# A change to a kernel

A Trainium2 kernel in raw Bass. Each change is traced through the code before it is run; then its result is given, and at the end why.

## The inputs

From the reference program:

~~~python
kernel_name = 'mk_adaln_d2_jaxref_r4_bd8e20'
~~~

The reference program's inputs, by name, type and shape:

~~~text
L0_attn_x: float32 [4, 1024, 256]
L0_attn_Wq: float32 [256, 256]
L0_attn_bq: float32 [256]
L0_attn_Wk: float32 [256, 256]
L0_attn_bk: float32 [256]
L0_attn_Wv: float32 [256, 256]
L0_attn_bv: float32 [256]
L0_attn_Wbeta: float32 [16, 256]
L0_attn_bbeta: float32 [16]
L0_attn_Wo: float32 [256, 256]
L0_attn_bo: float32 [256]
L0_attn_wq_conv: float32 [256, 4]
L0_attn_bq_conv: float32 [256]
L0_attn_wk_conv: float32 [256, 4]
L0_attn_bk_conv: float32 [256]
L0_attn_wv_conv: float32 [256, 4]
L0_attn_bv_conv: float32 [256]
L0_attn_norm_w: float32 [16]
L0_ffn_router_w: float32 [256, 16]
L0_ffn_wg_r: float32 [16, 256, 64]
L0_ffn_wu_r: float32 [16, 256, 64]
L0_ffn_wd_r: float32 [16, 64, 256]
L0_ffn_wg_s: float32 [2, 256, 128]
L0_ffn_wu_s: float32 [2, 256, 128]
L0_ffn_wd_s: float32 [2, 128, 256]
L0_c: float32 [4, 256]
L0_wmod: float32 [256, 1536]
L1_attn_W_in: float32 [256, 256]
L1_attn_b_in: float32 [256]
L1_attn_W_qkva: float32 [2048, 256]
L1_attn_b_qkva: float32 [2048]
L1_attn_W_y: float32 [256, 512]
L1_attn_b_y: float32 [256]
L1_attn_W_out: float32 [256, 256]
L1_attn_b_out: float32 [256]
L1_attn_h0_re: float32 [8, 32, 32]
L1_attn_h0_im: float32 [8, 32, 32]
L1_ffn_uzman_embeddings: float32 [8, 256]
L1_ffn_W1: float32 [8, 256, 1024]
L1_ffn_b1: float32 [8, 1024]
L1_ffn_W2: float32 [8, 1024, 256]
L1_ffn_b2: float32 [8, 256]
L1_ffn_onbellek_durumu: float32 [8]
L1_c: float32 [4, 256]
L1_wmod: float32 [256, 1536]
~~~

## The kernel

This version passes the check below. Parts that the changes do not touch are left out, as marked.

~~~python
from contextlib import ExitStack
import numpy as np
import concourse.bass as bass
from concourse import mybir
F32 = mybir.dt.float32
I32 = mybir.dt.int32
U32 = mybir.dt.uint32
ALU = mybir.AluOpType
ACT = mybir.ActivationFunctionType
AX = mybir.AxisListType
P = 128
B, L, D = 4, 1024, 256
KC = D // P
SEG = 128
NSEG = L // SEG
NT = B * SEG
H0, HD0, TAPS = 16, 16, 4
PAST = TAPS - 1
HC = P // HD0
E0, MID0, SHARED0 = 16, 64, 256
TILES0 = (E0 * MID0 + SHARED0) // P
SHARED_TILES = SHARED0 // P
# ... lines 23 to 25 left out
HG = 2
HP = 4
LEVELS = 7
INNER = 5
STEPS = LEVELS + 1
BLK = 32
# ... lines 32 to 34 left out
REGION = B * L + T1
TILES1 = (2 * B * L + E1 * (T1 - 1)) // T1
SLOT = 1024
SLOTS = 5
UP0_AT, DOWN0_AT = 0, TILES0 // 2
V_AT = DOWN0_AT + len(DOWN0)
QKA_AT = V_AT + 1
Y_AT = QKA_AT + 3
EXPERT_AT = Y_AT + 1
EXPERT_LOADS = [(w, e, half) for e in range(E1) for w in range(2) for half in range(2)]
LOADS = EXPERT_AT + len(EXPERT_LOADS)
STRIDE = 4096
CH = 32
ARENA = 22528
NCH = SEG // CH
SUB_STEPS = (1, 11, 15, 18, 20, 22, 24, 26, 27, 30)
GRAM_BANKS = [(4, 5, 0, 1), (2, 3, 6, 7)]
COLS = {}
def column_layout():
    at = 0
    for name, n in (("bqkv", 6), ("bqkv_conv", 6), ("w_conv", 24), ("norm_w", 1), ("bbeta", 1),
                    ("b_in", 2), ("b_qka", 12), ("b_y", 2), ("b1", E1 * HT1)):
        COLS[name] = (at, n)
        at += n
    return at
NCOLS = column_layout()
CONSTS = {}
def const_layout():
    at = 0
    for name, n in (("ident", P), ("ones16", P), ("ones", P), ("head_of", HP), ("rev16", 16), ("rev8", 8),
                    ("up8", 8), ("masks", LEVELS * 64), ("sel", ROUTED0 * P)):
        CONSTS[name] = (at, n)
        at += n
    return at
NCONST = const_layout()
ROWS = {"bo": (0, D), "b_out": (D, D), "b_v": (2 * D, 512), "cache": (2 * D + 512, E1)}
NROWS = 2 * D + 512 + E1
class Signal:
    def __init__(self, handle, stride):
        self.handle, self.stride, self.count = handle, stride, 0
def build(nc, ins, out):
    with ExitStack() as ctx:
        def sb(name, shape, dt=F32):
            return ctx.enter_context(nc.sbuf_tensor(name, shape, dt))
# ... lines 79 to 94 left out
        before = sb("before", [P, P])
# ... lines 96 to 107 left out
        def col(name, i=0):
            return cols[:, COLS[name][0] + i:COLS[name][0] + i + 1]
        def const(name):
            a, n = CONSTS[name]
            if a > CONSTS["masks"][0]:
                a -= LEVELS * 64
            return consts[:, a:a + n]
        def row(name):
            a, n = ROWS[name]
            return rows[:, a:a + n]
        ident = const("ident")
        sel = const("sel")[0:E0].rearrange("p (c j) -> p c j", c=ROUTED0)
        X = sb("X", [P, B, D])
# ... lines 121 to 130 left out
        VK = sb("VK", [P, 2, B, D])
        Kp = sb("Kp", [P, KC, B, P])
        NA = sb("NA", [P, 2, H0, B, CH])
# ... lines 134 to 143 left out
        def carve(offset, shape):
            n = int(np.prod(shape[1:]))
            flat = arena[0:shape[0], offset:offset + n]
            assert offset + n <= ARENA, (offset, n)
            names = "abcdef"[:len(shape) - 1]
            view = flat if len(shape) == 2 else flat.rearrange(
                f"p ({' '.join(names)}) -> p {' '.join(names)}",
                **{k: v for k, v in zip(names, shape[1:])})
            return view, offset + n
# ... lines 153 to 165 left out
        XX, _ = carve(14000, [P, 2, NCH, H0, HD0])
        WT, _ = carve(16048, [P, KC, NCH, SEG])
# ... lines 168 to 188 left out
        def level_table(hg, lev, r=slice(0, 2)):
            n = NT >> lev
            return TTs[hg][:, r] if lev == 0 else wide_T[:, r, NT - 2 * n:NT - n]
# ... lines 192 to 218 left out
        bank = [ctx.enter_context(nc.psum_tensor(f"bank{i}", [P, 512], F32)) for i in range(8)]
        signals = []
        def signal(name, stride=STRIDE):
            s = Signal(ctx.enter_context(nc.semaphore(name)), stride)
            signals.append(s)
            return s
# ... lines 225 to 232 left out
        started = signal("started")
        seg_open = signal("seg_open")
        passed = signal("passed")
        x_in = signal("x_in", 16)
        x_next_in = signal("x_next_in", 32)
        x_out = signal("x_out", 16)
# ... lines 239 to 245 left out
        ln_var_ok = signal("ln_var_ok")
        xn_ok = signal("xn_ok")
        px_free = signal("px_free")
        conv_ok = signal("conv_ok")
# ... lines 250 to 261 left out
        x_done = signal("x_done")
# ... lines 263 to 318 left out
        o_sq = signal("o_sq")
        ot_ok = signal("ot_ok")
        exp_ok = signal("exp_ok")
        sg_ok = signal("sg_ok")
# ... lines 323 to 353 left out
        def up(s, who=None):
            s.count += 1
            if who is not None:
                last[who] = s
            return s.handle, 1
        def up16(s):
            s.count += 16
            return s.handle, 16
        def top_up(eng, mine):
            for s in mine:
                assert s.count <= s.stride
                if s.count < s.stride:
                    eng.sem_inc(s.handle, s.stride - s.count)
                s.count = 0
        def turns(turn):
            turn(-1, False, True)
            for seg in range(NSEG - 1):
                turn(seg, True, True)
            turn(NSEG - 1, True, False)
        n_d = nc.dram_tensor("n_d", (NCH, CH, H0 * B, CH), F32, kind="Internal").ap()
        u_d = nc.dram_tensor("u_d", (2, H0 * B, 2, CH, CH), F32, kind="Internal").ap()
        h_d = nc.dram_tensor("h_d", (E1 * REGION + T1, D), F32, kind="Internal").ap()
        y_d = nc.dram_tensor("y_d", (TILES1 * T1, D), F32, kind="Internal").ap()
        x_d = nc.dram_tensor("x_d", (NSEG, P, B, D), F32, kind="Internal").ap()
        x_seg = ins["x"].rearrange("b (s p) d -> s p b d", p=SEG)
        out_seg = out.rearrange("b (s p) d -> s p b d", p=SEG)
        block = ctx.enter_context(nc.Block())
        TABLES = [(w_qkv, "w_qkv"), (w_beta, "w_beta"), (w_o, "w_o"), (w_router, "w_router"), (w_in, "w_in"),
                  (w_out, "w_out"), (w_emb, "w_emb"),
                  (cols, "cols"), (c_cols, "c_cols")]
        wmod = [arena[:, 12288 + i * KC * 1536:12288 + (i + 1) * KC * 1536].rearrange("p (k n) -> p k n", k=KC)
                for i in range(2)]
        masks = arena[:, 9216:9216 + LEVELS * 64]
        apart = arena[:, 4608:4608 + P].bitcast(I32)
        counting = arena[:, 5120:5120 + TILES1].bitcast(I32)
        @block.sync
        def _(sp):
            for t, name in TABLES:
                sp.dma_start(t[:], ins[name]).then_inc(tables_in.handle, 16)
            sp.dma_start(rows[:, :], ins["rows"].partition_broadcast(P)).then_inc(tables_in.handle, 16)
            m0, m1 = CONSTS["masks"][0], CONSTS["sel"][0]
            sp.dma_start(consts[:, 0:m0], ins["consts"][:, 0:m0]).then_inc(tables_in.handle, 16)
            sp.dma_start(consts[:, m0:], ins["consts"][:, m1:]).then_inc(tables_in.handle, 16)
            sp.dma_start(masks, ins["consts"][:, m0:m1]).then_inc(tables_in.handle, 16)
            for i in range(2):
                sp.dma_start(wmod[i], ins["wmod"][i]).then_inc(tables_in.handle, 16)
            for g in range(HG):
                for b in range(B):
                    sp.dma_start(H3[:, g, b, 1:3], ins["h0"][:, g]).then_inc(tables_in.handle, 16)
            def turn(seg, rest, nxt):
                def at(s, k):
                    return s.handle, (seg + 1) * s.stride + k
                sp.wait_ge(started.handle, (seg + 1) * 4 + 4)
                sp.sem_inc(seg_open.handle, 1)
                def load_next():
                    src = x_seg[bass.ds(seg + 2, 1)] if rest else x_seg[1:2]
                    sp.dma_start(X_next, src.rearrange("a p b d -> (a p) b d")).then_inc(*up16(x_next_in))
                if not rest:
                    sp.dma_start(X_next, x_seg[0:1].rearrange("a p b d -> (a p) b d")).then_inc(*up16(x_next_in))
                    sp.wait_ge(*at(xn_ok, 1))
                    load_next()
                def load(n):
                    if n >= SLOTS:
                        was = n - SLOTS
                        if was < DOWN0_AT:
                            free = at(up_mm, 2 * was + 2)
                        elif was < V_AT:
                            d = was - DOWN0_AT
                            free = at(down0_used, d + 1) if d + 1 < len(DOWN0) else at(res, 4)
                        elif was < QKA_AT:
                            free = at(v_mm, B)
                        elif was < Y_AT:
                            free = at(plane_mm, 4 * (was - QKA_AT + 1))
                        else:
                            free = at(y3_mm, KC)
                        sp.wait_ge(*free)
                    sp.dma_start(ring[:, n % SLOTS, :], ins["w_ring"][n]).then_inc(*up16(ring_in[n % SLOTS]))
                if rest:
                    here = x_seg[bass.ds(seg, 1)] if nxt else x_seg[NSEG - 1:NSEG]
                    sp.wait_ge(x_out.handle, (seg + 1) * x_out.stride)
                    sp.dma_start(X[:, :, :], here.rearrange("a p b d -> (a p) b d")).then_inc(*up16(x_in))
                    for n in range(SLOTS):
                        load(n)
                if nxt:
                    sp.wait_ge(*at(na_ok, 16))
                    sp.dma_start(n_d.rearrange("c s g t -> (c s) (g t)"),
                                 NA[:, 0].rearrange("p h b t -> p (h b t)")).then_inc(*up16(n_out))
                    sp.wait_ge(*at(n_out, 16))
                    for half in range(2):
                        src = n_d[2 * half:2 * half + 2].rearrange("c s g t -> g (c s) t")
                        sp.dma_start(Nsub[64 * half:64 * half + 64].rearrange("p c s t -> p (c s) t"), src)\
                            .then_inc(*up16(n_in))
                if rest:
                    for n in range(SLOTS, EXPERT_AT):
                        load(n)
                if nxt:
                    sp.wait_ge(*at(sub_ok, 1))
                    sp.dma_start(u_d.rearrange("a g c s t -> (a g) (c s t)"),
                                 Usub.rearrange("p c s t -> p (c s t)")).then_inc(*up16(u_out))
                    sp.wait_ge(*at(u_out, 16))
                    for c in range(NCH):
                        src = u_d[c // 2, :, c % 2].rearrange("g s t -> s g t")
                        sp.dma_start(NA[CH * c:CH * c + CH, 0].rearrange("p h b t -> p (h b) t"), src)\
                            .then_inc(*up16(u_in))
                if rest:
                    if nxt:
                        sp.wait_ge(*at(y3_mm, KC))
                        sp.wait_ge(*at(state_ok, HG))
                        load_next()
                    sp.wait_ge(*at(x_done, 6))
                    there = x_d[bass.ds(seg, 1)] if nxt else x_d[NSEG - 1:NSEG]
                    sp.dma_start(there.rearrange("a p b d -> (a p) b d"), X[:, :, :]).then_inc(*up16(x_out))
                    if nxt:
                        sp.wait_ge(*at(x_next_in, 16))
                sp.sem_inc(passed.handle, 1)
                top_up(sp, [x_in, x_next_in, x_out, n_out, n_in, u_out, u_in, *ring_in])
            turns(turn)
            TURNS = NSEG + 1
            sp.wait_ge(started.handle, 4 * TURNS + 4)
            sp.wait_ge(plan_ok.handle, 1)
            for e in range(E1):
                r = sp.value_load(pad_i[0:1, e:e + 1], min_val=0, max_val=E1 * REGION - T1)
                sp.dma_start(h_d[bass.ds(r, T1)].rearrange("(j p) d -> p j d", p=P), zeros).then_inc(*up16(zero_out))
            sp.dma_start(h_d[E1 * REGION:].rearrange("(j p) d -> p j d", p=P), zeros).then_inc(*up16(zero_out))
            def load_w1(i):
                e = sp.value_load(plan_i[0:1, 0, i:i + 1], min_val=0, max_val=E1 - 1)
                both = ins["w_ring"][bass.ds(e * 4 + EXPERT_AT, 2)]
                sp.dma_start(w1[:, i % 2], both.rearrange("n p c -> p n c")).then_inc(*up16(w1_in[i % 2]))
                sp.dma_start(b1[:, i % 2], ins["cols"][:, bass.ds(e * HT1 + COLS["b1"][0], HT1)])\
                    .then_inc(*up16(w1_in[i % 2]))
            def load_w2(i):
                e = sp.value_load(plan_i[0:1, 0, i:i + 1], min_val=0, max_val=E1 - 1)
                both = ins["w_ring"][bass.ds(e * 4 + EXPERT_AT + 2, 2)]
                sp.dma_start(w2[:, i % 2], both.rearrange("n p c -> p n c")).then_inc(*up16(w2_in[i % 2]))
                sp.dma_start(b2[:, i % 2], ins["b2"][bass.ds(e, 1)].rearrange("a d -> (a d)").partition_broadcast(P))\
                    .then_inc(*up16(w2_in[i % 2]))
            def load_rows(i):
                r = sp.value_load(plan_i[0:1, 1, i:i + 1], min_val=0, max_val=E1 * REGION)
                sp.dma_start(h_rows[:, i % 2], h_d[bass.ds(r, T1)].rearrange("(j p) d -> p j d", p=P))\
                    .then_inc(*up16(rows_in[i % 2]))
            def store_rows(i):
                sp.dma_start(y_d[i * T1:(i + 1) * T1].rearrange("(j p) d -> p j d", p=P), y_rows[:, i % 2])\
                    .then_inc(*up16(y_out[i % 2]))
            for i in range(2):
                load_w1(i)
            sp.wait_ge(h_out.handle, NSEG * h_out.stride)
            sp.wait_ge(zero_out.handle, 16 * (E1 + 1))
            for i in range(2):
                load_rows(i)
            for i in range(2):
                load_w2(i)
            for i in range(TILES1):
                if i + 2 < TILES1:
                    sp.wait_ge(turned.handle, i + 1)
                    load_rows(i + 2)
                    sp.wait_ge(hid1_ok.handle, 4 * (i + 1))
                    load_w1(i + 2)
                if i:
                    sp.wait_ge(y_ok.handle, i)
                    if i + 1 < TILES1:
                        load_w2(i + 1)
                    store_rows(i - 1)
            sp.wait_ge(y_ok.handle, TILES1)
            store_rows(TILES1 - 1)
            sp.wait_ge(x_out.handle, TURNS * x_out.stride)
            for s in range(3):
                sp.dma_start(x_of[:, s], x_d[s]).then_inc(*up16(x_back[s]))
            for s in range(NSEG):
                sp.wait_ge(mixed_ok.handle, s + 1)
                sp.dma_start(out_seg[s], mixed[:, s % 3]).then_inc(*up16(mixed_out[s % 3]))
                if s + 3 < NSEG:
                    sp.dma_start(x_of[:, s % 3], x_d[s + 3]).then_inc(*up16(x_back[s % 3]))
            for s in range(3):
                sp.wait_ge(mixed_out[s].handle, 16 * len(range(s, NSEG, 3)))
        @block.scalar
        def _(act):
            me = "act"
            NTAB = 16 * (len(TABLES) + 6 + HG * B)
            act.wait_ge(tables_in.handle, NTAB)
            act.activation(silu_c[:, :, :, :].rearrange("p a k b -> p (a k b)"),
                           c_cols[:, :, :, :].rearrange("p a k b -> p (a k b)"), ACT.Silu).then_inc(silu_done.handle, 1)
            act.wait_ge(emb_sum.handle, 1)
            act.activation(emb_rnorm[:, :], bank[1][:, 0:E1], ACT.Sqrt).then_inc(emb_root.handle, 1)
            act.wait_ge(emb_root.handle, 1)
            act.sem_inc(started.handle, 1)
            def turn(seg, rest, nxt):
                def at(s, k):
                    return s.handle, (seg + 1) * s.stride + k
                def settle():
                    s = last[me]
                    act.wait_ge(s.handle, (seg + 1) * s.stride + s.count)
                act.wait_ge(seg_open.handle, seg + 2)
                def norm_root(n):
                    act.wait_ge(*at(ln_var_ok, n + 1))
                    act.activation(ln_std[:, :], ln_var[:, :], ACT.Sqrt).then_inc(*up(ln_root, me))
                def norm_modulate(n, blk, which):
                    act.wait_ge(*at(ln_tr, n + 1))
                    for k in range(KC):
                        for b in range(B):
                            ins_ = act.activation(hT[:, k, b, :], bank[k][:, b * SEG:(b + 1) * SEG], ACT.Identity,
                                                  bias=shift_scale[:, blk, which, k, b:b + 1],
                                                  scale=shift_scale[:, blk, which + 1, k, b:b + 1])
                    ins_.then_inc(*up(hT_ok, me))
                def layer_norm(n, blk, which):
                    norm_root(n)
                    norm_modulate(n, blk, which)
                def delta_state():
                    act.wait_ge(*at(tx_mm, 1))
                    for j in range(NCH):
                        act.activation(XX[:, :, j].rearrange("p x h e -> p h x e"),
                                       bank[4 + j][:, :].rearrange("p (h x e) -> p h x e", h=H0, x=2), ACT.Copy)\
                            .then_inc(*up(xx_ok, me))
                    for k in range(KC):
                        act.wait_ge(*at(wt_mm, k + 1))
                        act.activation(WT[:, k].rearrange("p j t -> p (j t)"), bank[6 + k][:, :], ACT.Copy)\
                            .then_inc(*up(wt_ok, me))
                def delta_out():
                    act.wait_ge(*at(az_mm, 1))
                    for k in range(KC):
                        act.activation(Osq[:, k].rearrange("p b h e -> p (b h e)"), bank[4 + k][:, :], ACT.Square)\
                            .then_inc(*up(o_sq, me))
                    act.wait_ge(*at(o_var, 1))
                    act.activation(o_sum[:, 2], o_sum[:, 1], ACT.Sqrt).then_inc(*up(root, me))
                    for k in range(KC):
                        act.wait_ge(*at(ot_mm, k + 1))
                        act.activation(oT[:, k].rearrange("p b t -> p (b t)"), bank[2 + k][:, :], ACT.Copy)\
                            .then_inc(*up(ot_ok, me))
                if rest:
                    norm_root(0)
                if nxt:
                    if not rest:
                        layer_norm(0, 0, 0)
                    for z in range(3):
                        for k in range(KC):
                            n = z * KC + k
                            act.wait_ge(*at(proj, n + 1))
# ... lines 590 to 639 left out
                    def mag_sqrt(hg):
                        act.wait_ge(*at(mag_ok, hg + 1))
                        act.activation(t2[:, 0], t1[:, 0], ACT.Sqrt).then_inc(*up(mag_root, me))
# ... lines 643 to 716 left out
                top_up(act, [ln_root, hT_ok, px_ok, beta_ok, root, sq_ok, par_ok, k_tok_ok, v_tok_ok,
                             kpT_ok, xx_ok, wt_ok, o_sq, ot_ok, exp_ok, sg_ok, u_ok, plane_ok, mag_root,
                             hx_ok, laid, y2_ok, kt_ok, y3_ok, h_tok_ok, rt_root, rt_exp])
                act.sem_inc(started.handle, 1)
            turns(turn)
            for i in range(TILES1):
# ... lines 723 to 732 left out
        def _(dve):
            me = "dve"
            NTAB = 16 * (len(TABLES) + 6 + HG * B)
            steps = [0]
            def once(ins_):
                steps[0] += 1
                ins_.then_inc(mod_rows_taken.handle, 1)
                dve.wait_ge(mod_rows_taken.handle, steps[0])
# ... lines 741 to 762 left out
            once(dve.reciprocal(emb_rnorm[:, :], emb_rnorm[:, :]))
            dve.sem_inc(mod_cols.handle, 1)
            half_t = arena[:, 8192:8192 + 512]
            for i in range(8):
# ... lines 767 to 791 left out
            once(dve.tensor_copy(next_row[:, :], region[:, :]))
            dve.sem_inc(started.handle, 1)
            def turn(seg, rest, nxt):
                def at(s, k):
                    return s.handle, (seg + 1) * s.stride + k
                def settle():
                    s = last[me]
                    dve.wait_ge(s.handle, (seg + 1) * s.stride + s.count)
                def step(ins_):
                    ins_.then_inc(*up(dve_step, me))
                    settle()
                def norm_sums(n, rows_=X):
                    if rows_ is not X:
                        dve.wait_ge(*at(x_next_in, 16 if n in (0, 3) else 32))
                    if me in last:
                        settle()
                    for b in range(B):
                        ins_ = dve.bn_stats(ln_stats[:, b, :], rows_[:, b, :])
                    step(ins_)
                    dve.sem_inc(passed.handle, 1)
                    for b in range(B):
                        ins_ = dve.bn_aggr(ln_mv[:, b, :], ln_stats[:, b, :])
                    step(ins_)
                    dve.tensor_scalar(ln_var[:, :], ln_mv[:, :, 1], 1e-5, None, ALU.add).then_inc(*up(ln_var_ok, me))
                def norm_rows(n, rows_=X):
                    dve.wait_ge(*at(ln_root, n + 1))
                    step(dve.reciprocal(ln_rstd[:, :], ln_std[:, :]))
                    for b in range(B):
                        ins_ = dve.tensor_scalar(xn[:, b, :], rows_[:, b, :], ln_mv[:, b, 0:1], ln_rstd[:, b:b + 1],
                                                 ALU.subtract, ALU.mult)
                    ins_.then_inc(*up(xn_ok, me))
                def layer_norm(n, rows_=X):
                    norm_sums(n, rows_)
                    norm_rows(n, rows_)
                def residual(n, banks, blk, which, bias):
                    for j in range(2):
                        two = slice(2 * j, 2 * j + 2)
                        dve.wait_ge(*at(res, 2 * n + j + 1))
                        y = bank[banks[j]][:, :].rearrange("p (b d) -> p b d", b=2)
                        g = gates[:, blk, which, two]
                        if bias is None:
                            step(dve.tensor_tensor(xn[:, two], y, g, ALU.mult))
                        else:
                            step(dve.tensor_tensor(xn[:, two], y, row(bias).unsqueeze(1).to_broadcast([P, 2, D]),
                                                   ALU.add))
                            step(dve.tensor_tensor(xn[:, two], xn[:, two], g, ALU.mult))
                        dve.tensor_tensor(X[:, two], X[:, two], xn[:, two], ALU.add).then_inc(*up(x_done, me))
                dve.wait_ge(seg_open.handle, seg + 2)
                def flat4(v):
                    return v.rearrange("p k b h -> p (k b h)")
                def substitute(first, end):
                    for t in range(first, end):
                        part = sub_prod[:, :, 0:t * t].rearrange("p c (j s) -> p c j s", s=t)
                        step(dve.tensor_tensor(part, Usub[:, :, 0:t, 0:t],
                                               Nsub[:, :, t, 0:t].unsqueeze(2).to_broadcast([P, 2, t, t]), ALU.mult))
                        step(dve.tensor_reduce(Usub[:, :, 0:t, t], part, AX.X, ALU.add))
                def chunk(c):
                    q = slice(CH * c, CH * c + CH)
                    for k in range(KC):
                        dve.wait_ge(*at(ws_mm, KC * c + k + 1))
                        dve.tensor_tensor(Zc[q, k].rearrange("p j (h e) -> p j h e", e=HD0),
                                          XX[q, 0, :, k * HC:(k + 1) * HC],
                                          bank[2 + k][q, :].rearrange("p (j h e) -> p j h e", j=NCH, e=HD0), ALU.subtract)\
                           .then_inc(*up(z_ok, me))
                    for k in range(KC):
                        dve.wait_ge(*at(su_mm, KC * c + k + 1))
                        step(dve.tensor_tensor(S_add[:, k], bank[6 + k][:, :].rearrange("p (b j) -> p b j", b=B),
                                               const("ones16").unsqueeze(1).to_broadcast([P, B, P]), ALU.mult))
                        dve.tensor_tensor(S0[:, k], S0[:, k], S_add[:, k], ALU.add).then_inc(*up(s_ok, me))
                def delta_out():
                    dve.wait_ge(*at(o_sq, KC))
                    rq = flat4(norms[:, 1])
                    total, var, root_, f = [flat4(o_sum[:, i]) for i in range(4)]
                    step(dve.tensor_reduce(total, Osq.rearrange("p k b h e -> p (k b h) e"), AX.X, ALU.add))
                    step(dve.tensor_tensor(f, rq, rq, ALU.mult))
                    step(dve.tensor_tensor(total, total, f, ALU.mult))
                    dve.tensor_scalar(var, total, 1.0 / HD0, 1e-6, ALU.mult, ALU.add).then_inc(*up(o_var, me))
                    dve.wait_ge(*at(root, 2))
                    step(dve.reciprocal(f, root_))
                    step(dve.tensor_tensor(f, f, rq, ALU.mult))
                    for k in range(KC):
                        dve.tensor_tensor(On[:, k].rearrange("p b h e -> p (b h) e"),
                                          bank[4 + k][:, :].rearrange("p (g e) -> p g e", e=HD0),
                                          o_sum[:, 3, k].rearrange("p b h -> p (b h)").unsqueeze(2)
                                          .to_broadcast([P, B * HC, HD0]), ALU.mult).then_inc(*up(on_ok, me))
                if nxt:
                    if not rest:
                        layer_norm(0, X_next)
                if rest:
                    dve.wait_ge(*at(x_in, 16))
                    residual(0, (0, 1), 0, 0, "bo")
                    layer_norm(0)
                if nxt:
                    for z in range(3):
# ... lines 886 to 902 left out
                        for k in range(KC):
                            n = z * KC + k
                            dve.tensor_copy(past[:, n], PX[:, k, :, SEG:]).then_inc(*up(px_free, me))
                        dve.sem_inc(*up(conv_ok))
                    dve.wait_ge(*at(root, 1))
                    every = norms[:, :, :, :, :].rearrange("p z k b h -> p (z k b h)")
# ... lines 909 to 930 left out
                if rest:
                    def wide(v, n):
                        return v.unsqueeze(2).to_broadcast([P, B, n])
                    def pick(best, hot, scores, tie, rev, s1, s2, m):
                        n = rev.shape[-1]
                        step(dve.tensor_reduce(best, scores, AX.X, ALU.max))
                        step(dve.tensor_tensor(s1, scores, wide(best, n), ALU.is_equal))
                        if tie is not None:
                            step(dve.tensor_scalar(s1, s1, 1e30, -1e30, ALU.mult, ALU.add))
                            step(dve.tensor_tensor(s1, s1, tie, ALU.add))
                            step(dve.tensor_reduce(m, s1, AX.X, ALU.max))
                            step(dve.tensor_tensor(s1, s1, wide(m, n), ALU.is_equal))
                        step(dve.tensor_tensor(s2, s1, rev.unsqueeze(1).to_broadcast([P, B, n]), ALU.mult))
                        step(dve.tensor_reduce(m, s2, AX.X, ALU.max))
                        step(dve.tensor_tensor(hot, s2, wide(m, n), ALU.is_equal))
                    def hidden_tile(i):
                        h = hid0[:, i].rearrange("p b t -> p (b t)")
                        dve.wait_ge(*at(sg_ok, i + 1))
                        dve.wait_ge(*at(up_mm, i + 1))
                        ins_ = dve.tensor_tensor(h, sg0[:, i % 2].rearrange("p b t -> p (b t)"),
                                                 bank[3 * (i % 2) + 1][:, :], ALU.mult)
                        if i >= SHARED_TILES:
                            step(ins_)
                            ins_ = dve.tensor_tensor(h, h, bank[3 * (i % 2) + 2][:, :], ALU.mult)
                        ins_.then_inc(*up(hid0_ok, me))
# ... lines 956 to 979 left out
                    if nxt:
                        dve.wait_ge(*at(n_in, n_in.stride))
                    for i in range(SHARED_TILES, TILES0):
                        hidden_tile(i)
# ... lines 984 to 989 left out
                    if nxt:
                        substitute(SUB_STEPS[-1], CH)
                        dve.sem_inc(*up(sub_ok))
                    def values():
                        for b in range(B):
                            dve.wait_ge(*at(v_mm, b + 1))
                            step(dve.tensor_tensor(V3[:, b, :, 1:3, :].rearrange("p h r e -> p h (r e)"),
                                                   bank[4 + b][:, :].rearrange("p (h j) -> p h j", h=H1),
                                                   row("b_v").rearrange("p (h j) -> p h j", h=H1), ALU.add))
                            dve.tensor_scalar(V3[:, b, :, 0, :], V3[:, b, :, 2, :], -1.0, None, ALU.mult)\
                               .then_inc(*up(v3_ok, me))
                    flat = "p r b t -> p r (b t)"
                    def twice(v):
                        return v.unsqueeze(1).to_broadcast([P, 2, v.shape[-1]])
# ... lines 1004 to 1033 left out
                    for hg in range(HG):
# ... lines 1035 to 1059 left out
                        else:
                            dve.wait_ge(*at(zeroed, 1))
                        dve.sem_inc(passed.handle, 1)
                        take_scores(hg, 0)
                        settle()
                        for lev in range(LEVELS):
# ... lines 1066 to 1073 left out
                            def over(v):
                                return v.unsqueeze(1).unsqueeze(3).to_broadcast([P, 2, B * nb, m])
                            def tmp(t):
                                return t[:, :, 0:NT // 2].rearrange("p r (n m) -> p r n m", m=m)
# ... lines 1078 to 1087 left out
                            if lev == 0:
                                dve.wait_ge(*at(plane_ok, 6 * hg + 6))
                                dve.sem_inc(passed.handle, 1)
                            dve.tensor_tensor(tmp(u1), kk, over(Ta[:, 0]), ALU.mult).then_inc(*up(dve_step, me))
                            dve.tensor_tensor(tmp(u2), kk, over(Ta[:, 1]), ALU.mult).then_inc(*up(dve_step, me))
# ... lines 1093 to 1095 left out
                            dve.wait_ge(*at(scored, STEPS * hg + lev + 2))
                            dve.sem_inc(passed.handle, 1)
                            step(dve.tensor_tensor(q_hi, tmp(t1), tmp(t2), ALU.add))
                            dve.tensor_scalar(q_lo[:, 0], q_hi[:, 1], -1.0, None, ALU.mult).then_inc(*up(q_ready, me))
# ... lines 1100 to 1126 left out
                    def flat2(v):
                        return v.rearrange("p b e -> p (b e)")
# ... lines 1129 to 1134 left out
                    step(dve.tensor_tensor(rt[:, 11], rt[:, 7], rt[:, 9], ALU.add))
                    dve.sem_inc(*up(hot_ok))
                    dve.tensor_tensor(rs[:, 10], rs[:, 7], rs[:, 6], ALU.subtract).then_inc(*up(rt_gap, me))
                    dve.wait_ge(*at(rank_mm, 1))
# ... lines 1139 to 1145 left out
                    dve.tensor_copy(pos_now[:, :], pos.rearrange("p k b -> p (k b)")).then_inc(*up(pos_ok, me))
                    this = slice(NSEG - 1, NSEG) if not nxt else bass.ds(seg, 1)
                    step(dve.tensor_copy(where[:, this].rearrange("p s k b -> p (s k b)"), pos.rearrange("p k b -> p (k b)")))
                    dve.wait_ge(*at(rt_exp, 1))
# ... lines 1150 to 1158 left out
                if nxt and not rest:
                    dve.wait_ge(*at(n_in, n_in.stride))
                    substitute(1, CH)
                    dve.sem_inc(*up(sub_ok))
                    layer_norm(1, X_next)
                    for c in range(NCH):
                        chunk(c)
                    delta_out()
                settle()
                top_up(dve, [dve_step, ln_var_ok, xn_ok, px_free, conv_ok, kp_ok, na_ok, sub_ok, z_ok, s_ok, o_var, on_ok,
                             logit_sub, comb_ok, comb_copied, hid0_ok, x_done, mag_ok, v3_ok, a_ok,
                             q_ready, masked, state_ok, hsq_ok, rt_var, rt_gap, hot_ok,
                             pos_ok, k_ready])
                dve.sem_inc(started.handle, 1)
            turns(turn)
            planned = [0]
            def plan_step(ins_):
                planned[0] += 1
                ins_.then_inc(dve_step.handle, 1)
                dve.wait_ge(dve_step.handle, (NSEG + 1) * dve_step.stride + planned[0])
            dve.wait_ge(started.handle, 4 * (NSEG + 1) + 4)
            plan_step(dve.memset(zeros, 0.0))
# ... lines 1181 to 1222 left out
            def columns(i):
                dve.wait_ge(turned.handle, i + 1)
                if i >= 2:
                    dve.wait_ge(h1_mm.handle, 4 * (i - 1))
                dve.tensor_copy(h_cols[:, i % 2].rearrange("p k t -> p (k t)"), bank[6 + i % 2][:, :]).then_inc(*up(cols_ok))
# ... lines 1228 to 1240 left out
                    dve.wait_ge(mixed_out[s % 3].handle, 16 * (s // 3))
                m = mixed[:, s % 3]
                for b in range(B):
                    ins_ = dve.tensor_scalar(m[:, b], y_of[:, s % 3, 0, b], share[:, s, 0, b:b + 1], None, ALU.mult)
                plan_step(ins_)
                for b in range(B):
                    ins_ = dve.scalar_tensor_tensor(m[:, b], y_of[:, s % 3, 1, b], share[:, s, 1, b:b + 1], m[:, b],
                                                    ALU.mult, ALU.add)
                plan_step(ins_)
                plan_step(dve.tensor_tensor(m, m, gates[:, 1, 1], ALU.mult))
                dve.wait_ge(x_back[s % 3].handle, 16 * (s // 3 + 1))
                dve.tensor_tensor(m, m, x_of[:, s % 3], ALU.add).then_inc(*up(mixed_ok))
        @block.gpsimd
        def _(pool):
            me = "pool"
            pool.iota(apart, [[1, P]], base=0, channel_multiplier=-1).then_inc(numbered.handle, 1)
            pool.iota(counting, [[1, TILES1]], base=0, channel_multiplier=0).then_inc(numbered.handle, 1)
            for c in range(NCH):
                pool.wait_ge(numbered.handle, 2 + c)
                pool.iota(near[CH * c:CH * c + CH, :], [[1, CH]], base=0, channel_multiplier=-1).then_inc(numbered.handle, 1)
            pool.sem_inc(started.handle, 1)
            def turn(seg, rest, nxt):
                def at(s, k):
                    return s.handle, (seg + 1) * s.stride + k
                def settle():
                    s = last[me]
                    pool.wait_ge(s.handle, (seg + 1) * s.stride + s.count)
                if rest:
                    pool.wait_ge(*(at(sub_ok, 1) if nxt else at(ln_var_ok, 2)))
                    pool.sem_inc(passed.handle, 1)
                    pool.memset(near_score.rearrange("p h b r t -> p (h b r t)"), 0.0).then_inc(*up(zeroed, me))
                    pool.memset(Hx[:, :, :, :, :].rearrange("p b r h j -> p (b r h j)"), 0.0).then_inc(*up(zeroed, me))
                    pool.memset(score[:, :, :, :, :].rearrange("p h b r t -> p (h b r t)"), 0.0).then_inc(*up(zeroed, me))
                    settle()
                    pool.wait_ge(*at(h_tok_ok, 2))
                    pool.wait_ge(*at(pos_ok, 1))
                    pool.sem_inc(passed.handle, 1)
                    for k in range(2):
                        for b in range(B):
                            spot = bass.IndirectOffsetOnAxis(ap=pos_now[:, k * B + b:k * B + b + 1], axis=0)
                            pool.indirect_dma_start(out=h_d, out_offset=spot, in_=h_tok[:, b, :], in_offset=None)\
                                .then_inc(h_out.handle, 16)
                    pool.wait_ge(h_out.handle, (seg + 1) * h_out.stride)
                else:
                    pool.wait_ge(seg_open.handle, seg + 2)
                pool.sem_inc(passed.handle, 1)
                top_up(pool, [zeroed])
                pool.sem_inc(started.handle, 1)
            turns(turn)
            pool.wait_ge(spots_ok.handle, 1)
            for s in range(2):
                pool.wait_ge(y_out[s].handle, 16 * len(range(s, TILES1, 2)))
            for s in range(NSEG):
                if s >= 3:
                    pool.wait_ge(mixed_ok.handle, s - 2)
                for k in range(2):
                    for b in range(B):
                        spot = bass.IndirectOffsetOnAxis(ap=y_at[:, s, k, b:b + 1], axis=0)
                        pool.indirect_dma_start(out=y_of[:, s % 3, k, b], out_offset=None, in_=y_d, in_offset=spot)\
                            .then_inc(*up16(y_back[s % 3]))
        @block.tensor
        def _(pe):
            NTAB = 16 * (len(TABLES) + 6 + HG * B)
            mm = pe.matmul
            pe.wait_ge(tables_in.handle, NTAB)
            pe.wait_ge(emb_sq.handle, 2)
            esq = arena[:, 4096:4096 + KC * E1].rearrange("p (k e) -> p k e", k=KC)
            for k in range(KC):
                i_ = mm(bank[1][:, 0:E1], const("ones"), esq[:, k], start=(k == 0), stop=(k == KC - 1))
            i_.then_inc(emb_sum.handle, 1)
            for blk in range(2):
                for w, src in enumerate((0, 1, 3, 4)):
                    for kc in range(KC):
                        at_ = ((blk * 4 + w) * KC + kc) * B
                        for k in range(KC):
                            i_ = mm(bank[0][:, at_:at_ + B], wmod[blk][:, k, src * D + kc * P:src * D + kc * P + P],
                                    silu_c[:, blk, k, :], start=(k == 0), stop=(k == KC - 1))
            i_.then_inc(mod_cols.handle, 1)
            pe.wait_ge(mod_cols.handle, 2)
            c_wide = arena[:, 0:2 * KC * B * P].rearrange("p (a k b j) -> p a k b j", a=2, k=KC, b=B)
            for i in range(8):
                blk, g = i // 4, (i // 2) % 2
                for j in range(2):
                    b = 2 * (i % 2) + j
                    for k in range(KC):
                        src = (2 + 3 * g) * D
                        i_ = mm(bank[i][:, j * D:(j + 1) * D], c_wide[:, blk, k, b], wmod[blk][:, k, src:src + D],
                                start=(k == 0), stop=(k == KC - 1))
                i_.then_inc(mod_rows.handle, 1)
            pe.sem_inc(started.handle, 1)
            def turn(seg, rest, nxt):
                def at(s, k):
                    return s.handle, (seg + 1) * s.stride + k
                def rhs(t, k):
                    return t[:, k].rearrange("p b t -> p (b t)")
                def turn_rows(n):
                    pe.wait_ge(*at(xn_ok, n + 1))
                    for k in range(KC):
                        for b in range(B):
                            i_ = pe.transpose(bank[k][:, b * SEG:(b + 1) * SEG], xn[:, b, k * P:(k + 1) * P], ident)
                    i_.then_inc(*up(ln_tr))
                def layer_norm(n):
                    turn_rows(n)
                    pe.wait_ge(*at(hT_ok, n + 1))
                def channels(dst, w, cols_, src, n=KC):
                    for k in range(n):
                        i_ = mm(dst, w[:, k, cols_], rhs(src, k), start=(k == 0), stop=(k == n - 1))
                    return i_
                def tokens(banks, src, w):
                    for j in range(2):
                        for i in range(2):
                            for k in range(KC):
                                i_ = mm(bank[banks[j]][:, i * D:(i + 1) * D], src[:, k, 2 * j + i, :], w[:, k, :],
                                        start=(k == 0), stop=(k == KC - 1))
                        i_.then_inc(*up(res))
                def delta_inputs():
# ... lines 1357 to 1403 left out
                    for k in range(KC):
                        pe.wait_ge(*at(kpT_ok, 1 if k == 0 else KC))
                        if k:
                            pe.wait_ge(*at(v_tok_ok, 2))
                        pe.sem_inc(passed.handle, 1)
                        for b in range(B):
                            for c in range(NCH):
# ... lines 1411 to 1420 left out
                def delta_solve():
                    pe.wait_ge(*at(u_in, u_in.stride))
                    pe.wait_ge(*at(v_tok_ok, 2))
                    if rest:
                        pe.wait_ge(*at(state_ok, HG))
                        pe.wait_ge(*at(y2_ok, 2 * HG))
                    pe.sem_inc(passed.handle, 1)
                    for h in range(H0):
                        for b in range(B):
# ... lines 1430 to 1435 left out
                        pe.wait_ge(*at(xx_ok, NCH))
                        for j in range(NCH):
                            i_ = pe.transpose(bank[6 + k][:, j * SEG:(j + 1) * SEG],
                                              XX[:, 1, j, k * HC:(k + 1) * HC].rearrange("p h e -> p (h e)"), ident)
                        i_.then_inc(*up(wt_mm))
                def delta_chunks():
                    if rest:
                        pe.wait_ge(*at(h_tok_ok, 2))
                    for c in range(NCH):
                        q = slice(CH * c, CH * c + CH)
                        for k in range(KC):
                            pe.wait_ge(*at(wt_ok, KC))
                            if c:
                                pe.wait_ge(*at(s_ok, KC * (c - 1) + k + 1))
                            for j in range(NCH):
                                i_ = mm(bank[2 + k][q, j * P:(j + 1) * P], WT[:, k, j, q], S0[:, k, (j - c) % B, :],
                                        start=True, stop=True)
                            i_.then_inc(*up(ws_mm))
                        for k in range(KC):
                            for b in range(B):
                                mm(bank[4 + k][q, b * P:(b + 1) * P], Qc[:, k, b, q], S0[:, k, b, :],
                                   start=(b == 0), stop=False, skip_group_check=True)
                        for k in range(KC):
                            pe.wait_ge(*at(z_ok, KC * c + k + 1))
                            for b in range(B):
                                i_ = mm(bank[6 + k][:, b * P:(b + 1) * P], Kp[q, k, b, :], Zc[q, k, (b + c) % NCH, :],
                                        start=True, stop=True)
                            i_.then_inc(*up(su_mm))
                    for k in range(KC):
                        for b in range(B):
                            for h in range(HC):
                                e = slice(HD0 * h, HD0 * (h + 1))
                                for c in range(NCH):
                                    q = slice(CH * c, CH * c + CH)
                                    i_ = mm(bank[4 + k][q, b * P + HD0 * h:b * P + HD0 * (h + 1)], NA[q, 1, k * HC + h, b, :],
                                            Zc[q, k, (b + c) % NCH, e], start=False, stop=True, skip_group_check=True)
                    i_.then_inc(*up(az_mm))
                def delta_out():
                    for k in range(KC):
                        pe.wait_ge(*at(on_ok, k + 1))
                        for b in range(B):
                            i_ = pe.transpose(bank[2 + k][:, b * SEG:(b + 1) * SEG],
                                              On[:, k, b].rearrange("p h e -> p (h e)"), ident)
                        i_.then_inc(*up(ot_mm))
                pe.wait_ge(seg_open.handle, seg + 2)
                if rest:
                    tokens((0, 1), oT, w_o)
                if nxt:
                    if not rest:
                        layer_norm(0)
                    delta_inputs()
                if rest:
                    if nxt:
                        pe.wait_ge(*at(na_ok, 16))
                    else:
                        pe.wait_ge(*at(x_done, 2))
                    layer_norm(0)
                    for b in range(B):
                        for k in range(KC):
                            i_ = mm(bank[7][:, b * E0:(b + 1) * E0], hT[:, k, b, :], w_router[:, k, :],
                                    start=(k == 0), stop=(k == KC - 1))
                    i_.then_inc(*up(router))
                    def slot(n):
                        pe.wait_ge(*at(ring_in[n % SLOTS], 16 * (n // SLOTS + 1)))
                        return ring[:, n % SLOTS, :]
                    def spread(i):
                        mm(bank[3 * (i % 2) + 2][:, :], sel[:, i - SHARED_TILES, :], combT[:, :, :].rearrange("e b t -> e (b t)"),
                           start=True, stop=True).then_inc(*up(up_mm))
                    def turn_weights(n, src, width):
                        for b in range(B):
                            i_ = pe.transpose(bank[6][0:width, b * SEG:(b + 1) * SEG], src[:, b, :], ident)
                        i_.then_inc(*up(comb_tr))
                    for i in range(TILES0):
                        if i % 2 == 0:
                            both = slot(UP0_AT + i // 2).rearrange("p (g k c) -> p g k c", g=2, k=KC)
                        if i == SHARED_TILES + 2:
                            pe.wait_ge(*at(comb_ok, 1))
                            turn_weights(0, lg[:, 9], E0)
                            pe.wait_ge(*at(comb_copied, 1))
                            spread(i - 2)
                            spread(i - 1)
                        if i >= 2:
                            pe.wait_ge(*at(sg_ok, i - 1))
                            pe.wait_ge(*at(hid0_ok, i - 1))
                        c = slice((i % 2) * P, (i % 2 + 1) * P)
                        channels(bank[3 * (i % 2)][:, :], both[:, 0], c, hT).then_inc(*up(gate_mm))
                        i_ = channels(bank[3 * (i % 2) + 1][:, :], both[:, 1], c, hT)
                        if i < SHARED_TILES:
                            i_.then_inc(*up(up_mm))
                        elif i >= SHARED_TILES + 2:
                            spread(i)
# ... lines 1527 to 1553 left out
                    for hg in range(HG):
                        Q3, K2 = Q3s[hg], K2s[hg]
                        for k in range(STEPS):
# ... lines 1557 to 1569 left out
                            pe.wait_ge(*at(q_ready, hg * (STEPS + 1) + k + 1))
                            pe.sem_inc(passed.handle, 1)
                            for b in range(B):
                                for r in range(2):
# ... lines 1574 to 1673 left out
                else:
                    pe.wait_ge(*at(rank_mm, 1))
                pe.sem_inc(passed.handle, 1)
                top_up(pe, [ln_tr, proj, beta_mm, k_tok_mm, v_tok_mm, kpT_mm, gram_mm, tx_mm, wt_mm, ws_mm, su_mm, az_mm, ot_mm, nrm, res, router, comb_tr, gate_mm, up_mm, down0_used, u_mm, plane_mm, v_mm,
                            scored, y_mm, kt_mm, r_mm, y3_mm, h_tok_mm, rank_mm])
                pe.sem_inc(started.handle, 1)
            turns(turn)
            def turn_tile(i):
                pe.wait_ge(rows_in[i % 2].handle, 16 * (i // 2 + 1))
                if i >= 2:
                    pe.wait_ge(cols_ok.handle, i - 1)
                for k in range(KC):
                    for j in range(2):
                        i_ = pe.transpose(bank[6 + i % 2][:, k * T1 + j * P:k * T1 + (j + 1) * P],
                                          h_rows[:, i % 2, j, k * P:(k + 1) * P], ident)
                i_.then_inc(*up(turned))
            def hidden(i):
                pe.wait_ge(w1_in[i % 2].handle, 32 * (i // 2 + 1))
                pe.wait_ge(cols_ok.handle, i + 1)
                for t in range(HT1):
                    if i and t % 2 == 0:
                        pe.wait_ge(hid1_ok.handle, 4 * (i - 1) + t // 2 + 1)
                    for k in range(KC):
                        at_ = k * SLOT // KC + t % 4 * P
                        i_ = mm(bank[t // 2][:, (t % 2) * T1:(t % 2 + 1) * T1], w1[:, i % 2, t // 4, at_:at_ + P], h_cols[:, i % 2, k],
                                start=(k == 0), stop=(k == KC - 1))
                    if t % 2:
                        i_.then_inc(*up(h1_mm))
# ... lines 1702 to 1718 left out
INPUTS = {"x": (B, L + SEG, D), "w_qkv": (P, KC, 3 * D), "w_beta": (P, KC, H0), "w_o": (P, KC, D),
# ... lines 1720 to 1722 left out
def constants():
    t = np.zeros((P, NCONST), np.float32)
    def put(name, v):
        a, n = CONSTS[name]
        t[:v.shape[0], a:a + n] = v
# ... lines 1728 to 1732 left out
    put("rev16", np.tile(16.0 - np.arange(16), (P, 1)))
    put("rev8", np.tile(8.0 - np.arange(8), (P, 1)))
    put("up8", np.tile(1.0 + np.arange(8), (P, 1)))
# ... lines 1736 to 1745 left out
def kernel(**inputs):
# ... lines 1747 to 1749 left out
    def chunks(w):
        return w.reshape(-1, P, w.shape[-1]).transpose(1, 0, 2)
    def column(v):
        return v.reshape(-1, P).T
    def planes(w):
        v = w.reshape(HG, P, 4, 2, *w.shape[1:])
        return np.stack([v[g, :, c, r] for g in range(HG) for c in (3, 0, 1) for r in range(2)])
# ... lines 1757 to 1764 left out
    cols_ += [np.tile(a["L0_attn_norm_w"], P // HD0)[:, None], bbeta, column(a["L1_attn_b_in"]),
              planes(b_qkva).T, column(a["L1_attn_b_y"]), column(a["L1_ffn_b1"].reshape(-1))]
    h0 = np.stack([a["L1_attn_h0_re"], a["L1_attn_h0_im"]], 2).reshape(HG, P, 2, HD1).transpose(1, 0, 2, 3)
    def hidden_columns(shared, routed):
        both = [w.transpose(1, 0, 2).reshape(D, -1) for w in (shared, routed)]
        return np.concatenate(both, 1)
# ... lines 1771 to 1801 left out
    ins = {k: nc.dram_tensor(f"in_{k}", v.shape, mybir.dt.from_np(v.dtype), kind="ExternalInput").ap()
           for k, v in arrays.items()}
    out = nc.dram_tensor("out_x", (B, L, D), F32, kind="ExternalOutput").ap()
# ... lines 1805 to 1809 left out
~~~

## The check

Each version is built for the chip and then run in the instruction-level simulator with its race detector on. The run must end, and the outputs must be finite and agree with the reference within bounds. A version can fail by a data race, a semaphore race, a deadlock, NaN or inf, wrong values, a read of memory that it has not written, or a refusal by the build. The simulator fills memory that was never written with NaN and refuses most reads of bytes that still belong to an earlier tile. The race detector takes semaphore waits and drains, with what follows from them, as order. Queue order serves between TensorE's matmuls and transposes, except in the row-tile case below; on another engine it does not order a compute instruction's write after an earlier compute instruction's read, whatever the distance. It also counts as data races, when nothing orders them, two engines on one PSUM bank and 32-partition quadrant, reads included; two matmuls from different row tiles of one tiling mode into one bank and quadrant; and two Pool instructions in which different Q7 cores both read or both write the same 16 partitions, the cores being counted from each operand's start partition. A wait on an engine's compute instruction covers its earlier compute instructions. Most reads of SBUF or PSUM bytes last written under another tensor's name are refused, padding included.

## Change 1, to the kernel above

~~~diff
--- before.py
+++ after.py
@@ -403,8 +403,9 @@
             def turn(seg, rest, nxt):
                 def at(s, k):
                     return s.handle, (seg + 1) * s.stride + k
-                sp.wait_ge(started.handle, (seg + 1) * 4 + 4)
-                sp.sem_inc(seg_open.handle, 1)
+                if seg < 0:
+                    sp.wait_ge(started.handle, 4)
+                    sp.sem_inc(seg_open.handle, 1)
                 def load_next():
                     src = x_seg[bass.ds(seg + 2, 1)] if rest else x_seg[1:2]
                     sp.dma_start(X_next, src.rearrange("a p b d -> (a p) b d")).then_inc(*up16(x_next_in))
@@ -431,6 +432,8 @@
                 if rest:
                     here = x_seg[bass.ds(seg, 1)] if nxt else x_seg[NSEG - 1:NSEG]
                     sp.wait_ge(x_out.handle, (seg + 1) * x_out.stride)
+                    if seg > 0:
+                        sp.wait_ge(xn_ok.handle, seg * xn_ok.stride + 3)
                     sp.dma_start(X[:, :, :], here.rearrange("a p b d -> (a p) b d")).then_inc(*up16(x_in))
                     for n in range(SLOTS):
                         load(n)
@@ -542,7 +545,8 @@
                 def settle():
                     s = last[me]
                     act.wait_ge(s.handle, (seg + 1) * s.stride + s.count)
-                act.wait_ge(seg_open.handle, seg + 2)
+                if seg < 0:
+                    act.wait_ge(seg_open.handle, 1)
                 def norm_root(n):
                     act.wait_ge(*at(ln_var_ok, n + 1))
                     act.activation(ln_std[:, :], ln_var[:, :], ACT.Sqrt).then_inc(*up(ln_root, me))
@@ -836,7 +840,8 @@
                                                    ALU.add))
                             step(dve.tensor_tensor(xn[:, two], xn[:, two], g, ALU.mult))
                         dve.tensor_tensor(X[:, two], X[:, two], xn[:, two], ALU.add).then_inc(*up(x_done, me))
-                dve.wait_ge(seg_open.handle, seg + 2)
+                if seg < 0:
+                    dve.wait_ge(seg_open.handle, 1)
                 def flat4(v):
                     return v.rearrange("p k b h -> p (k b h)")
                 def substitute(first, end):
@@ -1282,7 +1287,7 @@
                                 .then_inc(h_out.handle, 16)
                     pool.wait_ge(h_out.handle, (seg + 1) * h_out.stride)
                 else:
-                    pool.wait_ge(seg_open.handle, seg + 2)
+                    pool.wait_ge(seg_open.handle, 1)
                 pool.sem_inc(passed.handle, 1)
                 top_up(pool, [zeroed])
                 pool.sem_inc(started.handle, 1)
@@ -1477,8 +1482,10 @@
                             i_ = pe.transpose(bank[2 + k][:, b * SEG:(b + 1) * SEG],
                                               On[:, k, b].rearrange("p h e -> p (h e)"), ident)
                         i_.then_inc(*up(ot_mm))
-                pe.wait_ge(seg_open.handle, seg + 2)
+                if seg < 0:
+                    pe.wait_ge(seg_open.handle, 1)
                 if rest:
+                    pe.wait_ge(ot_ok.handle, seg * ot_ok.stride + KC)
                     tokens((0, 1), oT, w_o)
                 if nxt:
                     if not rest:
~~~

### Trace

1. The hunks, in diff order.
 - SP turn head: `started` wait and `seg_open` increment happen only for seg = -1.
 - SP, before the `X` load: for seg > 0, a wait on `xn_ok` at `seg * stride + 3`.
 - ACT head: `seg_open >= 1`, only at seg = -1.
 - DVE head: the same.
 - Pool, not-rest branch: literal 1 in place of seg + 2.
 - PE head: `seg_open` only at seg = -1; for rest turns a wait on `ot_ok` at `seg * stride + KC` before `tokens((0, 1), oT, w_o)`.

2. Counts of `started` and `seg_open`. Four engines add 1 each before the turns, so SP passes 4 and raises `seg_open` to 1. No engine can add its turn -1 `started` before that, because all four wait for `seg_open` there (Pool takes its else branch). Can different increments meet the wait for 4? No. After the turns SP and DVE wait for `4 * TURNS + 4` = 40, which is 4 + 9*4, every increment. The stores and gathers after the turns therefore keep their full barrier. Pool's not-rest branch runs only at seg = -1, where seg + 2 is 1, so its hunk changes no value.

3. The `ot_ok` target. `turn(seg-1)` counts from base `seg * stride`. At seg 0 the target is 0 + 2, given by ACT `delta_out` of turn -1, two increments. At seg 3 it is 3*4096 + 2, from turn 2. At seg 7 it is 7*4096 + 2, from turn 6, which has nxt true. Each producer exists and does not depend on PE's new turn. No cycle forms: the edge points backwards in turns.

4. The `xn_ok` target. For seg 1 it is 4096 + 3, the third `xn_ok` of turn 0; for seg 7, the third of turn 6. Does it cover the last reader of `X`? `norm_rows` reads `X` for n = 0, 1, 2, while `norm_sums` waits for `x_next_in` 16 for n in (0, 3), so n = 3 uses `X_next`. The third increment sits on the last of the four `tensor_scalar` instructions of n = 2, and a wait on an engine's compute instruction covers its earlier compute instructions. The store of `X` is covered by `x_out` at (seg+1)*16: turn -1 tops up 16, and turn seg-1 makes (seg+1)*16. At seg 0 nothing in turn -1 reads `X`; both layer norms printed there take `X_next`. The overwrite is ordered.

5. Ring slots. `load(0)` to `load(4)` have no wait of their own, and the barrier used to cover the previous turn's readers. In turn seg-1 SP waited for `x_done` 6. That follows `residual(2, ...)`, which needs `res` 6 from PE. The Y slot is released by `y3_mm` KC, before the output projection that makes `res` 5 and 6. PE is done with up, down, V, QKA and Y slots there. Turn -1 uses no ring slot. Closed by `sp.wait_ge(*at(x_done, 6))`.

6. The other SP buffers. `X_next`: the second load of turn -1 may still fly as SP enters turn 0, yet the next `load_next` waits for turn 0's `state_ok`; DVE had waited for 32 in turn -1. `n_d` and `NA`: the store waits for this turn's `na_ok` 16. DVE reached it after `n_in` of the last turn and after this turn's `res`, and PE issued that `res` after its `u_in` wait. `u_d`: the store waits for `sub_ok` of this turn, later still. `x_next_in` in a middle turn waits for 16 and then tops up 16; its stride of 32 holds.

7. Semaphores across turns. Can an early top-up satisfy a wait of the next turn? A top-up ends exactly at the next base, and every `at(s, k)` with k >= 1 needs a real increment beyond it. DVE settles before its top-ups. The end of ACT's turn and PE's nxt tail are left out, but those lines are not changed. The first DVE settle of a rest turn uses count 1, from the first `step` of `residual(0, ...)`.

8. DVE and ACT running ahead. DVE waits for `x_in`, then `res` 1 of this turn, before writing `xn`. PE gives `res` after its earlier transposes of `xn`, and after `ot_ok` of ACT. ACT's first write, `ln_std`, waits for this turn's `ln_var_ok` 1, which follows DVE's old reciprocal and this turn's `res`. These chains restore the order among DVE, ACT and PE before either overwrites shared operands.

9. PE's banks. `tokens` writes banks 0 and 1, and `delta_inputs` then uses others, and 0 and 1 again through `GRAM_BANKS`. Can a reader of the last turn remain? `ot_ok` KC covers ACT's reads of banks 2 and 3. It also follows `ot_mm`, `on_ok` and `az_mm`, so DVE's reads of banks 4 and 5 in `delta_out` and of 2, 3, 6, 7 in `chunk` are behind it. DVE's rank read remains: its bank and its place relative to `on_ok` in a middle turn are in left-out lines. The PE tail `else: pe.wait_ge(*at(rank_mm, 1))` indicates rank comes before the delta tail on PE, though it does not settle DVE's order. No printed line shows a late bank 0 or 1 read.

10. Pool. In turn seg it clears `near_score`, `Hx` and `score` after `sub_ok` 1. DVE has by then waited for `sg_ok` and `up_mm` of this turn, so old ACT and PE readers are done. At seg 7 `ln_var_ok` 2 follows `residual(1)`, with the same effect. Can DVE rewrite `pos_now`, or ACT `h_tok`, while the eight scatters read them? Pool waits for `h_out` before ending its turn, and the next `zeroed` comes after that. DVE waits for `zeroed` 1 in the scan, ahead of the new `pos_now`; `h_tok` is rewritten after the scan. That closes the direct reuse. Where `h_tok` lies is left out, so an alias written early in the next turn cannot be excluded, nor is one shown.

11. Weighing. The new waits name existing earlier events with right counts, every instruction is a legal wait, and no memory grows. The riskiest new access is PE's write of banks 0 and 1 at turn start, closed by `ot_ok` through `on_ok` for all printed readers. Next is the `X` and ring refill, closed by `xn_ok` 3 and `x_done` 6. What remains is a possible data race in unseen tails. The forecast is a pass.

Verdict before the run: it passes the check (chance of passing: 76 in 100).

### Result

The version passed the check.

## Why change 1 passed

A near version failed with a data race:

~~~text
RaceCondition: Single-core race (core 0)
WRITE(X) without proper synchronization with prior op READ(X) which is DVE instruction #719, but this WRITE is only synchronized with DVE instructions through #718. The current op is SDMA packets on HWDGE queue of SP (qSPDynamicHW) engines 0,1,2,3,4,5,6,7,8,9,10,11,12,13,14,15 (#57 on engine 0).
Prior Instruction I-7492 : DVE BNStats wait:S[x_done]>=4102 out=[dt.float32@ln_stats_set:[[24, 128], [1, 6]]] in=[dt.float32@X_set:[[1024, 128], [1, 256]]] 
[cut]
~~~

From that version to this one:

~~~diff
--- before.py
+++ after.py
@@ -433,4 +433,6 @@
                     here = x_seg[bass.ds(seg, 1)] if nxt else x_seg[NSEG - 1:NSEG]
                     sp.wait_ge(x_out.handle, (seg + 1) * x_out.stride)
+                    if seg > 0:
+                        sp.wait_ge(xn_ok.handle, seg * xn_ok.stride + 3)
                     sp.dma_start(X[:, :, :], here.rearrange("a p b d -> (a p) b d")).then_inc(*up16(x_in))
                     for n in range(SLOTS):
~~~

With the per-turn `started` wait gone, the easiest break is SP's reload of `X` at the head of a turn. The older wait, `sp.wait_ge(x_out.handle, (seg + 1) * x_out.stride)`, reaches DVE only through `x_done` 6: the store waits for it, and `x_out` for the store. After `x_done` 6 DVE still runs a layer norm on `X`.

The near version's message shows this. The unordered reader is DVE #719, a `BNStats` of `X` waiting for `x_done` >= 4102, that is 4096 + 6 in turn 0. The SP DMA that writes `X` was ordered only through #718, which is likely the `X` add that raises `x_done` to 6.

The added `sp.wait_ge(xn_ok.handle, seg * xn_ok.stride + 3)` asks for 4099 at seg 1. That count is raised by the last `tensor_scalar` of the third layer norm, which reads `X` after the statistics, and a wait on an engine's compute instruction covers its earlier compute instructions. Seg 0 needs no such wait, because turn -1 normalises `X_next`. In the kernel before the change, `sp.wait_ge(started.handle, (seg + 1) * 4 + 4)` ordered the reload after DVE's whole previous turn. The rule comes from the check and the message.

On a chip. No chip run of this version is shown, and a pass in the simulator leaves that open.

The trace in hindsight. The forecast was right. Step 4 decided it: `xn_ok` 3 covers the `X` readers that come after `x_done` 6, which is the race the near version met. Its numbers recount: 4096 + 3 for seg 1, (seg+1)*16 for `x_out`, and 4 + 9*4 = 40 in step 2. Step 4's use of `X` for n = 1 and 2 rested on left-out calls, and the message's `BNStats` after 4102 supports it for the norm after `x_done` 6. Step 9 left DVE's rank read open, and step 10 left open a possible alias of `h_tok`; its order of the `h_tok` rewrite rested on unseen lines. The pass settles these doubts for the checker only.

To carry over. When a per-turn barrier is replaced by point waits, find for each refilled buffer the last reader of the previous turn and check that a wait reaches it; a store's completion covers only what the store itself waited for, not later reads of the same buffer.
